# Transformer layer: rotary causal attention, normalisation and gated feed-forward

A Trainium2 kernel in raw Bass, and a series of changes to it. Each change is traced through the code, then its result is given.

A Python list `plan` fixes one order of work items for two batches of 1024 rows in four chunks: projections, rotary splits, 144 score units with their `pv` products, then normalisation and the gated feed-forward network of each chunk. The Tensor engine fills a ring of three PSUM slots with scores and a `side` bank with most of the other `slotted` products. The Scalar engine exponentiates scores and empties products, the Vector engine masks, normalises and empties the rest, GpSimd rotates and forms gate products, and the Sync queue moves data. Engines are ordered only by counting semaphores, many of whose awaited values are positions in lists derived from `plan`. Exponentials are taken without a maximum, and a computed `flag` chooses a slower branch with a maximum when a range test fails.

## The inputs

The reference program's inputs, by name, type and shape:

~~~text
L0_attn_x: float32 [2, 1024, 128]
L0_attn_qkv: float32 [384, 128]
L0_attn_wo: float32 [128, 128]
L0_ffn_w_gate: int32 [384, 128]
L0_ffn_w_up: int32 [384, 128]
L0_ffn_w_down: int32 [128, 384]
~~~

## The kernel

This version passes the check below. Parts that the changes do not touch are left out, as marked.

~~~python
from contextlib import ExitStack
import concourse.bass as bass
from concourse import mybir
F32 = mybir.dt.float32
BF16 = mybir.dt.bfloat16
I32 = mybir.dt.int32
ALU = mybir.AluOpType
ACT = mybir.ActivationFunctionType
AX_X, AX_XYZ = mybir.AxisListType.X, mybir.AxisListType.XYZ
P = 128
B, S, D = 2, 1024, 128
HEADS, DH = 16, 8
HID = 384
NHC = HID // P
C = 512
CT = C // P
HALVES = S // C
NCH = B * HALVES
NT = S // P
SCORE_SCALE = float(DH) ** -0.5
DEQUANT = 1.0 / 127.0
EPS = 1e-5
WINDOW, V_LIMIT = 1e20, 1e12
RING = 3
NP = 8
LAG = 4
ACT_AHEAD, DVE_AHEAD = 0, 0
SETS, GROUPS = 2, 2
SH = HEADS // SETS
TERMS = 9
ROWS = TERMS * DH
def group_units(half):
    units = []
    first = half * CT
    for i in range(first):
        for jp in range(2):
            units.append(([(jp, jl, i, 0, C, 0) for jl in range(2)], None, [i] if jp else []))
    for jp in range(2):
        units.append(([(jp, jl, first, 0, C, 0) for jl in range(2)], "first", [first] if jp else []))
    for jp in range(2):
        pieces = []
        for jl in range(2):
            pieces += [(jp, jl, first + 1, 0, 3 * P, P), (jp, jl, first + 3, 3 * P, P, 3 * P)]
        units.append((pieces, "outer", [first + 1, first + 3] if jp else []))
    units.append(([(jp, jl, first + 2, 2 * P * jp, 2 * P, 2 * P) for jp in range(2) for jl in range(2)],
                  "inner", [first + 2]))
    return units
def make_plan():
    def attend(b, half):
        units = group_units(half)
        return [("score", b, half, st, g, n, n == len(units) - 1 and g == 1)
                for st in range(SETS) for g in range(GROUPS) for n in range(len(units))]
    def prepare(c, at=0, step=1):
        items = [(at, ("xT", c)), (at + 1, ("q", c)), (at + 3, ("k", c)), (at + 5, ("v", c))]
        if c:
            items += [(at + 2 + step * i, ("rotate", c, i // 8, i % 8)) for i in range(16)]
        return items
    def finish(e, at):
        kinds = [("oT", e, 0), ("oT", e, 1), ("onT", e), ("proj", e), ("stats", e, 0), ("scale", e, 0), ("x1T", e),
                 ("gate", e, 0), ("up", e, 0), ("gate", e, 1), ("up", e, 1), ("gate", e, 2), ("up", e, 2),
                 ("down", e), ("stats", e, 1), ("scale", e, 1)]
        return list(zip(at, kinds))
    def weave(units, *extras):
        extra = sorted((x for xs in extras for x in xs), key=lambda x: x[0])
        out = []
        for i, u in enumerate(units):
            while extra and extra[0][0] <= i:
                out.append(extra.pop(0)[1])
            out.append(u)
        return out + [it for _, it in extra]
    plan = [("weights",)] + [it for _, it in prepare(0)[:4]] + [("load", 0), ("load", 1)]
    plan += [it for _, it in prepare(1)]
    plan += weave(attend(0, 0), prepare(2, 6, 1.5))
    plan += weave(attend(0, 1), prepare(3, 30, 1.0), [(6, ("ffnw", 0)), (7, ("ffnw", 1)), (8, ("ffnw", 2))],
                  finish(0, [8, 9, 11, 13, 15, 17, 19, 21, 22, 24, 25, 27, 28, 32, 34, 37]))
    plan += weave(attend(1, 0) + attend(1, 1),
                  finish(1, [7, 9, 11, 13, 14, 16, 18, 20, 22, 24, 25, 27, 28, 30, 31, 34]),
                  finish(2, [26.5, 27.5, 33, 36, 37, 40, 42, 44, 46, 48, 50, 52, 54, 58, 59, 62]),
                  [(54, ("oT", 3, 0))])
    out, due, seen, block = [], [], 0, 0
    total = sum(it[0] == "score" for it in plan)
    loads = []
    order = [(0, 0), (0, 1), (1, 0), (1, 1)]
    def split_for(k):
        b, half = order[k // 2]
        return all(("rotate", b * HALVES + h, 1, 7) in out for h in range(half + 1) if b or h)
    for it in plan:
        out.append(it)
        while loads and split_for(loads[0]):
            out.append(("load", loads.pop(0)))
        if it[0] != "score":
            continue
        due.append((seen + LAG, ("pv", seen)))
        if it[6]:
            if block + 2 < 2 * NCH:
                loads.append(block + 2)
            due.append((seen + LAG + 1, ("outputs", block)))
            block += 1
        while due and (due[0][0] <= seen or seen == total - 1):
            out.append(due.pop(0)[1])
        seen += 1
    last = [it for _, it in finish(3, [0] * 16)[1:]]
    return out + last[:2] + [("flag", None)] + last[2:]
def ahead(plan, n):
    out, floor = [], 0
    for it in plan:
        if it[0] in ("score", "pv", "load"):
            out.append(it)
            continue
        at, passed = len(out), 0
        while at > floor and passed < n:
            at -= 1
            passed += out[at][0] == "score"
        out.insert(at, it)
        floor = at + 1
    return out
def build(nc, x, qkv, wo, w_gate, w_up, w_down, cos_t, sin_t, out, stacks):
    plan = make_plan()
    tail = [it for it in plan if it[0] == "proj"][-1][1]
    slotted = [it for it in plan if it[0] in ("weights", "xT", "q", "k", "v", "ffnw", "score", "oT", "onT", "proj", "x1T",
                                              "flag", "gate", "up", "down")]
    side_items = [it for it in slotted if it[0] != "score" and not (it[0] in ("xT", "q", "k") and it[1] == 0)
                  and not (it[0] in ("oT", "onT", "proj", "x1T", "gate", "up", "down") and it[1] == tail and it != ("oT", tail, 0))]
    scores = [it for it in plan if it[0] == "score"]
    units = {half: group_units(half) for half in range(HALVES)}
    blocks = []
    for it in scores:
        if it[1:4] not in blocks:
            blocks.append(it[1:4])
    finishing = [it[1] for it in plan if it[0] == "proj"]
    qk_items = [it for it in plan if it[0] in ("q", "k")]
    by_act = [it for it in slotted if it[0] in ("xT", "v", "ffnw", "onT", "x1T", "gate")
              or (it[0] == "up" and it[1] != tail)
              or (it[0] in ("q", "k") and it[1] > 0)]
    by_dve = [it for it in slotted if it[0] in ("weights", "oT", "proj", "down", "flag")]
    with ExitStack() as ctx:
        def sb(name, shape, dt=F32):
            return ctx.enter_context(nc.sbuf_tensor(name, shape, dt))
        def sem(name):
            return ctx.enter_context(nc.semaphore(name))
        slots = [ctx.enter_context(nc.psum_tensor(f"slot{i}", [P, 2, C], F32)) for i in range(RING)]
        o_acc = ctx.enter_context(nc.psum_tensor("o_acc", [P, C], F32))
        side = ctx.enter_context(nc.psum_tensor("side", [P, C], F32))
        ident = sb("ident", [P, P])
        ident_bf = sb("ident_bf", [P, P], BF16)
        future = sb("future", [P, P], BF16)
        x_sb = sb("x_sb", [P, B * NT, P])
        xT = sb("xT", [P, 2, C])
        w_qkv = sb("w_qkv", [P, 3, P])
        w_o = sb("w_o", [P, P])
        w_ffn_i = sb("w_ffn_i", [P, 3, HID], I32)
        w_ffn = w_ffn_i[:].bitcast(F32)
        wT = sb("wT", [P, 3, P])
        woT = sb("woT", [P, P])
        ffT = sb("ffT", [P, 3, HID])
# ... lines 156 to 158 left out
        rot = sb("rot", [P, 2, C])
        qk = sb("qk", [P, 2, C])
        parts = sb("parts", [P, 2, 3, C], BF16)
        qs = sb("qs", [ROWS, 2, SH, C], BF16)
        ks = sb("ks", [ROWS, SETS, HALVES, SH, C], BF16)
        vs = sb("vs", [P, B * NT, SETS * 4, GROUPS, 32])
        p_sb = sb("p_sb", [P, NP, 2, C])
        o_sb = sb("o_sb", [P, SETS, C])
        den_inv = sb("den_inv", [P, SETS, CT * 4, GROUPS])
        o_rows = sb("o_rows", [P, CT, SETS, 64])
        o_n = sb("o_n", [P, C])
        y = sb("y", [P, 2, CT, P])
        x1T = sb("x1T", [P, C])
        st6 = sb("st6", [P, CT, 6])
        mv = sb("mv", [P, CT, 2])
        minus_half = sb("minus_half", [P, CT])
        ve = sb("ve", [P, CT])
        rstd = sb("rstd", [P, CT])
        gu = sb("gu", [P, 2, 2, C])
        eg = sb("eg", [P, 2, C])
        hT = sb("hT", [P, NHC, C])
        in_range = sb("in_range", [P, CT * 4, GROUPS])
        v_peak = sb("v_peak", [P, NCH, GROUPS])
        v_small = sb("v_small", [P, NCH * GROUPS])
        fast_ok = sb("fast_ok", [P, 4])
        flag = sb("flag", [1, 1], I32)
        x_loaded = [sem(f"x_loaded{c}") for c in range(NCH)]
        w_qkv_loaded = sem("w_qkv_loaded")
        w_o_loaded = sem("w_o_loaded")
        w_ffn_loaded = sem("w_ffn_loaded")
        rope_loaded = sem("rope_loaded")
        ident_ready = sem("ident_ready")
        vs_preset = sem("vs_preset")
        ffn_dequantised = sem("ffn_dequantised")
        product_ready = sem("product_ready")
        act_emptied = sem("act_emptied")
        dve_emptied = sem("dve_emptied")
        exp_done = sem("exp_done")
        zeros_masked = sem("zeros_masked")
        pv_done = sem("pv_done")
        o_copied = sem("o_copied")
        part_ready = sem("part_ready")
        v_checked = sem("v_checked")
        fast_ok_ready = sem("fast_ok_ready")
        mask_ready = sem("mask_ready")
        stacks_fetched = sem("stacks_fetched")
        scored = sem("scored")
        maximum_ready = sem("maximum_ready")
        exponentiated = sem("exponentiated")
        probs_ready = sem("probs_ready")
        transposed = sem("transposed")
        keys_first = sem("keys_first")
        summed = sem("summed")
        head_done = sem("head_done")
        tile_products = sem("tile_products")
        tile_copies = sem("tile_copies")
        tile_rows = sem("tile_rows")
        tile_rstd = sem("tile_rstd")
        tile_written = sem("tile_written")
        stack_written = [sem(f"stack_written{c}") for c in range(NCH)]
        stacks_loaded = [sem(f"stacks_loaded{k}") for k in range(len(blocks))]
        dve_chain = sem("dve_chain")
        pool_chain = sem("pool_chain")
        stats_ready = sem("stats_ready")
        rstd_ready = sem("rstd_ready")
        rows_normalised = sem("rows_normalised")
        hidden_ready = sem("hidden_ready")
        out_written = [sem(f"out_written{i}") for i in range(2)]
        block = ctx.enter_context(nc.Block())
        def number(items, it):
            return items.index(it) + 1
        def home(it):
            if it[0] == "score":
                return slots[scores.index(it) % RING]
            if it in side_items:
                return side
            if it[1] == tail and it[0] not in ("xT", "q", "k"):
                bank, half = {"oT": (0, it[-1]), "onT": (1, 0), "proj": (1, 1), "x1T": (2, 1), "gate": (it[-1], 0),
                              "up": (it[-1], 1), "down": (0, 0)}[it[0]]
                return slots[bank][:, half]
            return {"q": slots[0][:, 0], "k": slots[0][:, 1], "xT": slots[1][:, 0]}[it[0]]
        wide = [p_sb[:, i].rearrange("p a c -> p (a c)") for i in range(NP)]
        masked, keep, probs, probsT, low = wide[0], wide[1], wide[2], wide[3], wide[6]
# ... lines 242 to 247 left out
        def flag_of(eng):
            eng.wait_ge(dve_emptied, number(by_dve, ("flag", None)))
            return eng.value_load(flag[0:1, 0:1], min_val=0, max_val=1)
        def careful(eng, head_work, tile_work):
            with eng.Fori(0, B) as b:
                with eng.Fori(0, HALVES) as half:
                    with eng.Fori(0, CT) as t:
                        tiles = b * NT + half * CT + t
                        with eng.Fori(0, HEADS // 2) as pair:
                            with eng.Fori(0, 2) as g:
                                head_work(b, half, t, pair, g, tiles * HEADS + pair * 2 + g)
                        if tile_work is not None:
                            tile_work(tiles)
        def last_product(k):
            return number(slotted, [i for i in scores if i[1:4] == blocks[k]][-1])
        def wait_product(eng, it):
            eng.wait_ge(product_ready, number(slotted, it))
        def wait_emptied(eng, it):
            if it[0] == "score":
                eng.wait_ge(zeros_masked, number(scores, it))
            elif it in by_act:
                eng.wait_ge(act_emptied, number(by_act, it))
            else:
                eng.wait_ge(dve_emptied, number(by_dve, it))
        chunk_rows = x.rearrange("b (c t p) d -> (b c) p t d", c=HALVES, p=P)
        out_rows = out.rearrange("b (c t p) d -> (b c) p t d", c=HALVES, p=P)
        def key_halves(k):
            b, half, st = blocks[k]
            had = {h for bb, h, ss in blocks[:k] if (bb, ss) == (b, st)}
            return [h for h in range(half + 1) if not had or h > max(had)]
        @block.sync
        def _(sp):
# ... lines 280 to 284 left out
            for c in range(2, NCH):
                sp.dma_start(x_sb[:, c * CT:(c + 1) * CT, :], chunk_rows[c]).then_inc(x_loaded[c], 16)
            for n, w in enumerate((w_gate, w_up)):
                sp.dma_start(w_ffn_i[:, n, :].rearrange("p (t d) -> p t d", t=NHC),
                             w.rearrange("(t p) d -> p t d", p=P)).then_inc(w_ffn_loaded, 16)
            sp.dma_start(w_ffn_i[:, 2, :], w_down).then_inc(w_ffn_loaded, 16)
            for it in plan:
                if it[0] in ("q", "k") and it[1] == 0 or it[0] == "rotate" and it[3] == 7:
                    c = it[1]
# ... lines 294 to 321 left out
            def fetch(b, half, t, pair, g, n):
                sp.wait_ge(head_done, n + 1)
                rows_of = lambda c, i: stacks[c, i].rearrange("t (d h) s -> t d h s", d=DH)
                for h in range(HALVES):
                    src = stacks[bass.ds(b * HALVES + h, 1), 1].rearrange("o t (d h) s -> h (o t d) s", d=DH)
                    src = src[bass.ds(pair * 2 + g, 1)].to_broadcast([3, 3 * DH, C])
                    sp.dma_start(ks[:, 0, 0, h], src).then_inc(stacks_fetched, 16)
                for part in range(3):
                    src = stacks[bass.ds(b * HALVES + half, 1), 0, part].rearrange("o (d h) s -> h (o d) s", d=DH)
                    src = src[bass.ds(pair * 2 + g, 1), :, bass.ds(t * P, P)].to_broadcast([3, DH, P])
                    sp.dma_start(qs[3 * DH * part:3 * DH * (part + 1), 0, 0, 0:P], src).then_inc(stacks_fetched, 16)
            def send(tiles):
                sp.wait_ge(tile_rows, 5 * tiles + 5)
                sp.dma_start(out.rearrange("b s d -> (b s) d")[bass.ds(tiles * P, P)], row).then_inc(tile_written, 16)
            with sp.If(ok == 0):
                careful(sp, fetch, send)
                sp.wait_ge(tile_written, 16 + 16 * B * NT)
        def rotate_step(eng, nce, link, c, n, src, step):
            cs = slice(c % HALVES * C, (c % HALVES + 1) * C)
            if step == 0:
                if n == 1 or c:
                    eng.wait_ge(part_ready, 3 * (2 * c + n))
                link(nce.tensor_tensor(rot[:, 0], src[:], cos_sb[:, cs], ALU.mult))
            elif step in (1, 2):
                lo, hi = ((0, 64), (64, 0))[step - 1]
                link(nce.tensor_tensor(rot[lo:lo + 64, 1], src[hi:hi + 64], sin_sb[hi:hi + 64, cs], ALU.mult))
            elif step == 3:
                link(nce.tensor_tensor(qk[:, n], rot[:, 0], rot[:, 1], ALU.add))
            elif step == 4:
                if c > 0:
                    eng.wait_ge(stack_written[c - 1], 6 * 16)
                nce.tensor_copy(parts[:, n, 0], qk[:, n]).then_inc(part_ready, 1)
            elif step == 5:
                eng.wait_ge(part_ready, 3 * (2 * c + n) + 1)
                link(nce.tensor_tensor(rot[:, 0], qk[:, n], parts[:, n, 0], ALU.subtract))
            elif step == 6:
                nce.tensor_copy(parts[:, n, 1], rot[:, 0]).then_inc(part_ready, 1)
            else:
                eng.wait_ge(part_ready, 3 * (2 * c + n) + 2)
                nce.tensor_tensor(parts[:, n, 2], rot[:, 0], parts[:, n, 1], ALU.subtract).then_inc(part_ready, 1)
        @block.gpsimd
        def _(pool):
            chain = [0]
            def link(ins):
                chain[0] += 1
                ins.then_inc(pool_chain, 1)
                pool.wait_ge(pool_chain, chain[0])
            link(nc.gpsimd.memset(ident[:], 0.0))
            nc.gpsimd.affine_select(out=ident[:], in_=ident[:], compare_op=ALU.not_equal, fill=1.0, base=0,
                                    pattern=[[-1, P]], channel_multiplier=1).then_inc(ident_ready, 1)
            pool.wait_ge(ident_ready, 1)
            nc.gpsimd.tensor_copy(ident_bf[:], ident[:])
            link(nc.gpsimd.memset(future[:], 0.0))
            nc.gpsimd.affine_select(out=future[:], in_=future[:], compare_op=ALU.is_ge, fill=-1e30, base=0,
                                    pattern=[[1, P]], channel_multiplier=-1).then_inc(ident_ready, 1)
            link(nc.gpsimd.memset(vs[:, 0:CT], 0.0))
            for g in range(GROUPS):
                last = nc.gpsimd.memset(vs[:, 0:CT, :, g, 16 + 8 * g:24 + 8 * g], 1.0)
            last.then_inc(vs_preset, 1)
            link(nc.gpsimd.memset(vs[:, CT:B * NT], 0.0))
            for g in range(GROUPS):
                last = nc.gpsimd.memset(vs[:, CT:B * NT, :, g, 16 + 8 * g:24 + 8 * g], 1.0)
            last.then_inc(vs_preset, 1)
            link(nc.gpsimd.memset(minus_half[:], -0.5))
            pool.wait_ge(w_ffn_loaded, 48)
            nc.gpsimd.tensor_scalar(w_ffn, w_ffn_i[:], DEQUANT, None, ALU.mult).then_inc(ffn_dequantised, 1)
            done = {"rstd": 0, "hidden": 0}
            for it in plan:
                kind = it[0]
                if kind == "rotate":
                    _, c, n, step = it
                    if step == 0:
                        pool.wait_ge(act_emptied, number(by_act, ("qk"[n], c)))
                    if step in (1, 2):
                        if done["rstd"]:
                            pool.wait_ge(rstd_ready, done["rstd"])
                        if done["hidden"]:
                            pool.wait_ge(hidden_ready, done["hidden"])
                    rotate_step(pool, nc.gpsimd, link, c, n, raw[:, n], step)
                elif kind == "stats":
                    n = 2 * finishing.index(it[1]) + it[2]
                    pool.wait_ge(stats_ready, n + 1)
                    nc.gpsimd.tensor_tensor(rstd[:], ve[:], minus_half[:], ALU.pow).then_inc(rstd_ready, 1)
                    done["rstd"] += 1
                elif kind == "gate" and it[1] != tail:
                    m = (3 * finishing.index(it[1]) + it[2]) % 2
                    pool.wait_ge(act_emptied, number(by_act, it))
                    link(nc.gpsimd.tensor_scalar(eg[:, m], eg[:, m], 1.0, 0.5, ALU.add, ALU.mult))
                    link(nc.gpsimd.tensor_tensor(eg[:, m], gu[:, m, 0], eg[:, m], ALU.mult))
                elif kind == "up" and it[1] != tail:
                    e, hc = finishing.index(it[1]), it[2]
                    m = (3 * e + hc) % 2
                    pool.wait_ge(act_emptied, number(by_act, it))
                    if e:
                        pool.wait_ge(product_ready, number(slotted, ("down", finishing[e - 1])))
                    nc.gpsimd.tensor_tensor(hT[:, hc], gu[:, m, 1], eg[:, m], ALU.mult).then_inc(hidden_ready, 1)
                    done["hidden"] += 1
            with pool.If(flag_of(pool) == 0):
                pool.wait_ge(rows_normalised, 2 * NCH)
                nc.gpsimd.memset(causal[:], 1.0).then_inc(mask_ready, 1)
                pool.wait_ge(mask_ready, 1)
                nc.gpsimd.affine_select(out=causal[:], in_=causal[:], compare_op=ALU.is_ge, fill=0.0,
                                        base=(NT - 1) * P, pattern=[[-1, 2 * S]],
                                        channel_multiplier=1).then_inc(mask_ready, 1)
                with pool.Fori(0, B * NT) as tiles:
                    for half in range(2):
                        pool.wait_ge(tile_rows, 5 * tiles + (1, 4)[half])
                        nc.gpsimd.tensor_tensor(rstd[:, 0:1], ve[:, 0:1], minus_half[:, 0:1],
                                                ALU.pow).then_inc(tile_rstd, 1)
        @block.scalar
        def _(act):
            act.dma_start(x_sb[:, 0:CT, :], chunk_rows[0]).then_inc(x_loaded[0], 16)
            for it in ahead(plan, ACT_AHEAD):
                kind = it[0]
                if it in by_act:
# ... lines 437 to 453 left out
                elif kind == "ffnw":
                    nc.scalar.activation(ffT[:, it[1]], side[:, 0:HID], ACT.Copy).then_inc(act_emptied, 1)
                elif kind == "score":
                    u = scores.index(it)
                    wait_product(act, it)
# ... lines 459 to 463 left out
                elif kind == "outputs":
                    k = it[1]
                    last_unit = max(u for u, i in enumerate(scores) if i[1:4] == blocks[k])
                    act.wait_ge(pv_done, last_unit + 1)
                    if k >= 2:
# ... lines 469 to 491 left out
            def head(b, half, t, pair, g, n):
                act.wait_ge(maximum_ready, n + 1)
                nc.scalar.activation(probs, masked, ACT.Exp, bias=shift, scale=SCORE_SCALE).then_inc(exponentiated, 1)
                act.wait_ge(transposed, n + 1)
                nc.scalar.activation(probsT, slots[1][:].rearrange("p a c -> p (a c)"),
                                     ACT.Copy).then_inc(keys_first, 1)
            def tile(tiles):
                act.wait_ge(tile_products, 5 * tiles + 1)
                nc.scalar.activation(attnT, side[:, 0:P], ACT.Copy).then_inc(tile_copies, 1)
                act.wait_ge(tile_products, 5 * tiles + 3)
                nc.scalar.activation(row_T, side[:, 0:P], ACT.Copy).then_inc(tile_copies, 1)
                act.wait_ge(tile_products, 5 * tiles + 4)
                nc.scalar.activation(row_eg, slots[0][:, 0, 0:HID], ACT.Tanh, scale=0.5).then_inc(tile_copies, 1)
# ... lines 505 to 507 left out
        def _(dve):
            chain = [0]
            def link(ins):
                chain[0] += 1
                ins.then_inc(dve_chain, 1)
                dve.wait_ge(dve_chain, chain[0])
            link(nc.vector.memset(in_range[:], 1.0))
            for it in ahead(plan, DVE_AHEAD):
                kind = it[0]
                if kind == "weights":
# ... lines 518 to 523 left out
                elif kind in ("q", "k") and it[1] == 0:
                    wait_product(dve, it)
                    dve.wait_ge(rope_loaded, 32)
                    for step in range(8):
                        rotate_step(dve, nc.vector, link, 0, "qk".index(kind), home(it), step)
                elif kind == "v":
                    c = it[1]
                    dve.wait_ge(act_emptied, number(by_act, it))
                    for g in range(GROUPS):
                        last = nc.vector.tensor_reduce(v_peak[:, c, g:g + 1],
                                                       vs[:, c * CT:(c + 1) * CT, :, g, 8 * g:8 * g + 8],
                                                       AX_XYZ, ALU.max, apply_absolute_value=True)
                    last.then_inc(v_checked, 1)
                elif kind == "score":
                    u = scores.index(it)
                    dve.wait_ge(exp_done, u + 1)
# ... lines 540 to 543 left out
                elif kind == "oT":
                    e, st = finishing.index(it[1]), it[2]
                    wait_product(dve, it)
                    strips = home(it)[:].rearrange("p (t r) -> p t r", r=32)
                    link(nc.vector.reciprocal(den_inv[:, st], strips[:, :, 16:32:8]))
                    link(nc.vector.scalar_tensor_tensor(out=in_range[:], in0=den_inv[:, st], scalar=1.0 / WINDOW,
                                                        in1=in_range[:], op0=ALU.is_ge, op1=ALU.mult))
                    link(nc.vector.scalar_tensor_tensor(out=in_range[:], in0=den_inv[:, st], scalar=WINDOW,
                                                        in1=in_range[:], op0=ALU.is_le, op1=ALU.mult))
                    if e:
# ... lines 554 to 561 left out
                elif kind == "flag":
                    dve.wait_ge(v_checked, NCH)
                    link(nc.vector.tensor_reduce(fast_ok[:, 0:1], in_range[:].rearrange("p a g -> p (a g)"), AX_X, ALU.min))
                    link(nc.vector.tensor_scalar(v_small[:], v_peak[:].rearrange("p c g -> p (c g)"), V_LIMIT, None,
                                                 ALU.is_le))
                    link(nc.vector.tensor_reduce(fast_ok[:, 1:2], v_small[:], AX_X, ALU.min))
                    nc.vector.tensor_tensor(fast_ok[:, 2:3], fast_ok[:, 0:1], fast_ok[:, 1:2],
                                            ALU.mult).then_inc(fast_ok_ready, 1)
                    wait_product(dve, it)
                    link(nc.vector.tensor_reduce(fast_ok[0:1, 3:4], side[0:1, 0:P], AX_X, ALU.min))
                    nc.vector.tensor_copy(flag[:], fast_ok[0:1, 3:4]).then_inc(dve_emptied, 1)
                elif kind in ("proj", "down"):
# ... lines 574 to 583 left out
                elif kind == "stats":
# ... lines 585 to 588 left out
                    for t in range(CT):
                        last = nc.vector.bn_stats(st6[:, t], y[:, e % 2, t])
                    link(last)
                    for t in range(CT):
                        last = nc.vector.bn_aggr(mv[:, t], st6[:, t])
                    link(last)
                    nc.vector.tensor_scalar(ve[:], mv[:, :, 1], EPS, None, ALU.add).then_inc(stats_ready, 1)
                elif kind == "scale":
# ... lines 597 to 602 left out
                elif kind == "up" and it[1] == tail:
                    n = 3 * finishing.index(it[1]) + it[2]
                    dve.wait_ge(act_emptied, number(by_act, ("gate", *it[1:])))
                    link(nc.vector.tensor_scalar(eg[:, n % 2], eg[:, n % 2], 1.0, 0.5, ALU.add, ALU.mult))
                    link(nc.vector.tensor_tensor(eg[:, n % 2], home(("gate", *it[1:]))[:], eg[:, n % 2], ALU.mult))
                    wait_product(dve, it)
                    nc.vector.tensor_tensor(hT[:, it[2]], home(it)[:], eg[:, n % 2], ALU.mult).then_inc(hidden_ready, 1)
            def head(b, half, t, pair, g, n):
# ... lines 611 to 620 left out
                dve.drain()
                nc.vector.tensor_reduce(top, masked, AX_X, ALU.max)
                dve.drain()
                nc.vector.tensor_scalar(shift, top, -SCORE_SCALE, None, ALU.mult).then_inc(maximum_ready, 1)
# ... lines 625 to 636 left out
            def norm_stats():
                dve.drain()
                nc.vector.bn_stats(st6[:, 0], row)
                dve.drain()
                nc.vector.bn_aggr(mv[:, 0], st6[:, 0])
                dve.drain()
                nc.vector.tensor_scalar(ve[:, 0:1], mv[:, 0, 1:2], EPS, None, ALU.add).then_inc(tile_rows, 1)
            def norm_scale():
                nc.vector.tensor_scalar(row, row, mv[:, 0, 0:1], rstd[:, 0:1], ALU.subtract,
                                        ALU.mult).then_inc(tile_rows, 1)
# ... lines 647 to 671 left out
        def _(pe):
            def mm(o, lhsT, rhs, start=True, stop=True, **kw):
                return nc.tensor.matmul(o, lhsT, rhs, start=start, stop=stop, **kw)
            for it in plan:
                kind = it[0]
                if it in side_items[1:]:
                    wait_emptied(pe, side_items[side_items.index(it) - 1])
                if kind == "weights":
                    pe.wait_ge(ident_ready, 1)
                    pe.wait_ge(w_qkv_loaded, 16)
                    for n in range(3):
                        nc.tensor.transpose(side[:, n * P:(n + 1) * P], w_qkv[:, n], ident[:])
                    pe.wait_ge(w_o_loaded, 16)
                    last = nc.tensor.transpose(side[:, 3 * P:4 * P], w_o[:], ident[:])
                elif kind == "xT":
                    c = it[1]
                    pe.wait_ge(x_loaded[c], 16)
                    for t in range(CT):
                        last = nc.tensor.transpose(home(it)[:, t * P:(t + 1) * P], x_sb[:, c * CT + t], ident[:])
                elif kind in ("q", "k"):
                    c, n = it[1], "qk".index(kind)
# ... lines 693 to 699 left out
                elif kind == "ffnw":
                    pe.wait_ge(ffn_dequantised, 1)
                    for hc in range(NHC):
                        last = nc.tensor.transpose(side[:, hc * P:(hc + 1) * P],
                                                   w_ffn[:, it[1], hc * P:(hc + 1) * P], ident[:])
                elif kind == "score":
                    _, b, half, st, g, n, _ = it
                    diag = units[half][n][1]
                    k, u = blocks.index((b, half, st)), scores.index(it)
                    if u == 0:
                        pe.wait_ge(ident_ready, 2)
                    if u >= RING:
                        pe.wait_ge(zeros_masked, u - RING + 1)
# ... lines 713 to 719 left out
                    for jl in range(2 if diag else 0):
                        bank = home(it)[:, jl]
                        blocks_in = {"first": bank[:, 0:P].unsqueeze(1),
                                     "outer": bank.rearrange("p (a c) -> p a c", c=P)[:, 0:CT:CT - 1],
                                     "inner": bank.rearrange("p (a c) -> p a c", a=2)[:, :, 0:P]}[diag]
                        last = mm(blocks_in, ident_bf[:],
                                  future[:].unsqueeze(1).to_broadcast([P, blocks_in.shape[1], P]), start=False,
                                  skip_group_check=True)
                elif kind == "pv":
# ... lines 729 to 752 left out
                elif kind == "oT":
                    e, st = finishing.index(it[1]), it[2]
                    pe.wait_ge(o_copied, 2 * e + st + 1)
                    for t in range(CT):
                        last = nc.tensor.transpose(home(it)[:, t * P:(t + 1) * P], o_sb[:, st, t * P:(t + 1) * P],
                                                   ident[:])
                elif kind == "onT":
                    wait_emptied(pe, ("oT", it[1], 1))
                    for t in range(CT):
                        last = nc.tensor.transpose(home(it)[:, t * P:(t + 1) * P],
                                                   o_rows[:, t].rearrange("p a r -> p (a r)"), ident[:])
                elif kind == "proj":
                    wait_emptied(pe, ("onT", it[1]))
                    for t in range(CT):
                        last = mm(home(it)[:, t * P:(t + 1) * P], o_n[:, t * P:(t + 1) * P], woT[:])
                elif kind == "x1T":
                    e = finishing.index(it[1])
                    pe.wait_ge(rows_normalised, 2 * e + 1)
                    for t in range(CT):
                        last = nc.tensor.transpose(home(it)[:, t * P:(t + 1) * P], y[:, e % 2, t], ident[:])
                elif kind == "flag":
                    pe.wait_ge(fast_ok_ready, 1)
                    last = mm(side[0:1, 0:P], fast_ok[:, 2:3], ident[:])
                elif kind in ("gate", "up"):
                    wait_emptied(pe, ("x1T", it[1]))
# ... lines 778 to 801 left out
            def tile(tiles):
                pe.wait_ge(head_done, HEADS * tiles + HEADS + 1)
                nc.tensor.transpose(side[:, 0:P], attn_rows, ident[:]).then_inc(tile_products, 1)
                pe.wait_ge(tile_copies, 3 * tiles + 1)
                mm(side[:, P:2 * P], attnT, woT[:]).then_inc(tile_products, 1)
                pe.wait_ge(tile_rows, 5 * tiles + 2)
                nc.tensor.transpose(side[:, 0:P], row, ident[:]).then_inc(tile_products, 1)
                pe.wait_ge(tile_copies, 3 * tiles + 2)
                for n in range(2):
# ... lines 811 to 821 left out
_INS = ["L0_attn_x", "L0_attn_qkv", "L0_attn_wo", "L0_ffn_w_gate", "L0_ffn_w_up", "L0_ffn_w_down"]
def rope_tables():
    import numpy as np
    inv = (1.0 / np.float32(10000.0) ** (np.arange(0, DH, 2, dtype=np.float32) / np.float32(DH))).astype(np.float32)
    ang = np.arange(S, dtype=np.float32)[:, None] * inv[None, :]
    d = np.arange(P) // HEADS
    cos = np.cos(ang).astype(np.float32).T[d % (DH // 2)]
    sin = np.sin(ang).astype(np.float32).T[d % (DH // 2)]
    sin = np.where((d < DH // 2)[:, None], sin, -sin).astype(np.float32)
    return np.ascontiguousarray(cos), np.ascontiguousarray(sin)
def kernel(**inputs):
# ... lines 833 to 839 left out
    for name, a in [(n, inputs[n]) for n in _INS] + [("cos", cos), ("sin", sin)]:
        a = _np.ascontiguousarray(a)
        arrays[f"in_{name}_dram"] = a
        args.append(nc.dram_tensor(f"in_{name}_dram", a.shape, _mybir.dt.from_np(a.dtype), kind="ExternalInput").ap())
    args.append(nc.dram_tensor("out_0_dram", (B, S, D), F32, kind="ExternalOutput").ap())
    args.append(nc.dram_tensor("stacks_dram", (NCH, 2, 3, P, C), BF16, kind="Internal").ap())
# ... lines 846 to 849 left out
~~~

## The check

Each version is built for the chip and then run in the instruction-level simulator with its race detector on. The run must end, and the outputs must be finite and agree with the reference within bounds. A version can fail by a data race (a PSUM bank conflict among them), a semaphore race, a deadlock, NaN or inf, wrong values, a read of memory that it has not written, or a refusal by the build. The simulator fills memory that was never written with NaN and refuses most reads of bytes that still belong to an earlier tile.

## Change 1, to the kernel above

~~~diff
--- before.py
+++ after.py
@@ -24,7 +24,7 @@
 RING = 3
 NP = 8
 LAG = 4
-ACT_AHEAD, DVE_AHEAD = 0, 0
+ACT_AHEAD, DVE_AHEAD = 2, 2
 SETS, GROUPS = 2, 2
 SH = HEADS // SETS
 TERMS = 9
@@ -103,7 +103,8 @@
     return out + last[:2] + [("flag", None)] + last[2:]
 def ahead(plan, n):
     out, floor = [], 0
-    for it in plan:
+    last = max(i for i, it in enumerate(plan) if it[0] == "score")
+    for it in plan[:last + 1]:
         if it[0] in ("score", "pv", "load"):
             out.append(it)
             continue
@@ -113,7 +114,7 @@
             passed += out[at][0] == "score"
         out.insert(at, it)
         floor = at + 1
-    return out
+    return out + plan[last + 1:]
 def build(nc, x, qkv, wo, w_gate, w_up, w_down, cos_t, sin_t, out, stacks):
     plan = make_plan()
     tail = [it for it in plan if it[0] == "proj"][-1][1]
~~~

The lookahead constants both go from 0 to 2, and `ahead` now moves items only in the plan up to the last score, appending the rest unchanged. Two things are to be checked: whether each `pv_done` and `product_ready` count awaited by a moved item is reachable from the scores left ahead of it, and whether increments of `act_emptied` and `dve_emptied` still follow `by_act` and `by_dve`.

`outputs` is due at `seen + LAG + 1`, so for blocks 0 to 6 it stands after score L+5, where L is the block's last score. Moved past two scores, it keeps scores 0 to L+3 ahead of it on the Scalar engine. There `act.wait_ge(pv_done, last_unit + 1)` needs pv L, which the Tensor engine issues after score L+4; that score's `pe.wait_ge(zeros_masked, u - RING + 1)` asks L+2. For block 6, L is 117: 121 scores stand ahead and 119 are asked. Any other moved item of `slotted` after score u keeps u-1 scores ahead, and its product lies behind score u, which asks u-2. Block 7 ends at score 143, the last; its `outputs` and `("oT", 3, 1)` lie in `plan[last + 1:]`, behind all 144 scores. Every count is reachable.

`floor = at + 1` stops each moved item from passing the one inserted before it, and the tail is appended in plan order. `by_act` and `by_dve` filter `slotted` in plan order and hold no scores. The n-th increment therefore still belongs to the n-th entry.

Verdict: it passes the check.

Result: the version passed the check.

## Change 2, on top of change 1

~~~diff
--- before.py
+++ after.py
@@ -24,7 +24,7 @@
 RING = 3
 NP = 8
 LAG = 4
-ACT_AHEAD, DVE_AHEAD = 2, 2
+ACT_AHEAD, DVE_AHEAD = 1, 2
 SETS, GROUPS = 2, 2
 SH = HEADS // SETS
 TERMS = 9
~~~

`ACT_AHEAD` goes from 2 to 1 while `DVE_AHEAD` stays at 2, so the two engines move their items by different distances. Two things are to be checked: whether each `act_emptied` count awaited by the Vector engine is reachable without a later `zeros_masked` increment, and whether each `pv_done` count awaited under `outputs` is reachable from the scores the Scalar engine has already handled.

In the `"v"` branch the Vector engine runs `dve.wait_ge(act_emptied, number(by_act, it))`. `("v", 3)` stands after score 54. Moved past two scores, the Vector wait has masks 0 to 52 ahead of it, 53 increments of `zeros_masked`. The Scalar engine moves the item past one and first handles scores 0 to 53. Score 53 asks the Tensor engine for `zeros_masked` 51, and the item's own product lies behind score 54, which asks 52. For `("v", 2)`, after score 10, 9 are given and 8 asked; chunks 0 and 1 come before any score. The tail's `gate` waits lie behind score 143, where nothing moves. No later mask is needed.

For blocks 0 to 6, `outputs` stands after score L+5, L being the block's last score, and now lands before score L+5, with scores 0 to L+4 handled. It awaits `pv_done` L+1; pv L follows score L+4, which asks `zeros_masked` L+2. Block 6, with L = 117, has 122 handled against 119 asked. Block 7's `outputs` lies in `plan[last + 1:]`, after all 144. Each count is reachable.

Verdict: it passes the check.

Result: the version passed the check.

## Change 3, to the kernel above

~~~diff
--- before.py
+++ after.py
@@ -24,7 +24,7 @@
 RING = 3
 NP = 8
 LAG = 4
-ACT_AHEAD, DVE_AHEAD = 0, 0
+ACT_AHEAD, DVE_AHEAD = 1, 2
 SETS, GROUPS = 2, 2
 SH = HEADS // SETS
 TERMS = 9
~~~

`ACT_AHEAD` goes from 0 to 1 and `DVE_AHEAD` from 0 to 2, with `ahead` itself left as it was. Two things are to be checked: whether every `pv_done` count awaited under `outputs` is reachable from the scores the Scalar engine handles first, and whether every `product_ready` count the Vector engine awaits for a moved item is reachable from the `zeros_masked` increments before it.

For blocks 0 to 6, `outputs` is due at `seen + LAG + 1` and lands one score earlier, still with the exponentials that its pv items need. Block 7 ends at score 143, and the flush at `seen == total - 1` puts pv 139 to 143 and `outputs` directly behind that score. `ahead` with n = 1 passes score 143, so the Scalar engine has handled 143 scores when it waits for `pv_done` 144. Pv 143 needs the exponential of score 143, which is queued behind this wait, so 144 is unreachable.

On the Vector engine `("oT", 3, 1)` comes after the same flush and passes two scores, landing before score 142 with `zeros_masked` at 142. Its `wait_product(dve, it)` needs a product that the Tensor engine issues after pv 142 and pv 143. Pv 142 needs score 142 masked, count 143, and that mask stands behind the `oT` wait. This circle is met first: the exponential of score 142 exists, so only the mask holds the Tensor engine at pv 142. The Scalar circle would stop it at pv 143.

Verdict: it deadlocks.

Result: the version deadlocked.

~~~text
DeadlockException: Deadlock detected!
simulate(): machine quiescent with 45 timeline(s) still parked — deadlock:
  core 0 I-1132: parked on SemWait { wait: SyncWait { sync_type: semaphore, id: 116, ant_name: Some("pv_done"), wait_mode: sem_ge_imm, wait_value: Some(144), wait_reg: None }, receive_overhead_ns: 4 }
  core 0 I-163: parked on SemWait { wait: SyncWait { sync_type: semaphore, id: 152, ant_name: Some("rows_normalised"), wait_mode: sem_ge_imm, wait_value: Some(8), wait_reg: None }, receive_overhead_ns: 0 }
  core 0 I-1776: parked on SemWait { wait: SyncWait { sync_type: semaphore, id: 111, ant_name: Some("product_ready"), wait_mode: sem_ge_imm, wait_value: Some(202), wait_reg: None }, receive_overhead_ns: 7 }
[cut]
~~~
